# A change to a kernel

A Trainium2 kernel in raw Bass. Each change is traced through the code before it is run; then its result is given, and at the end why.

## The inputs

From the reference program:

~~~python
kernel_name = 'mk_prb_d2_jaxref_r8_4517a7'
~~~

The reference program's inputs, by name, type and shape:

~~~text
L0_attn_h: float32 [16, 256, 128]
L0_attn_Wqvk: float32 [128, 384]
L0_attn_Wo: float32 [128, 128]
L0_ffn_router_w: float32 [8, 128]
L0_ffn_router_b: float32 [8]
L0_ffn_W: float32 [8, 128, 256]
L0_ffn_V: float32 [8, 128, 256]
L0_ffn_W_out: float32 [8, 256, 128]
L1_attn_Wq: float32 [8, 16, 16]
L1_attn_Wk: float32 [8, 16, 16]
L1_attn_Wv: float32 [8, 16, 16]
L1_attn_W1: float32 [128, 128]
L1_attn_W2: float32 [128, 128]
L1_attn_gn_w: float32 [128]
L1_attn_gn_b: float32 [128]
L1_ffn_Wr: float32 [128, 8]
L1_ffn_br: float32 [8]
L1_ffn_W1: float32 [8, 128, 512]
L1_ffn_b1: float32 [8, 512]
L1_ffn_W2: float32 [8, 512, 128]
L1_ffn_b2: float32 [8, 128]
~~~

## The kernel

This version passes the check below. Parts that the changes do not touch are left out, as marked.

~~~python
from contextlib import ExitStack
import concourse.bass as bass
from concourse import mybir
F32 = mybir.dt.float32
F32R = mybir.dt.float32r
BF16 = mybir.dt.bfloat16
U32 = mybir.dt.uint32
ALU = mybir.AluOpType
ACT = mybir.ActivationFunctionType
AX = mybir.AxisListType
ds = bass.ds
P = 128
B, S, D = 16, 256, 128
N = B * S
NT = N // P
TB = S // P
EPS = 1e-5
H0, HD0 = 16, 8
H1, HD1 = 8, 16
E = 8
# ... lines 21 to 27 left out
GH = 4
# ... lines 29 to 32 left out
RING = 8
PAIRS = RING // 2
R0 = 9 * HD0
# ... lines 36 to 43 left out
def build(nc, a, out):
    ctx = ExitStack()
    with ctx:
        def sb(name, shape, dt=F32, where=ctx):
            return where.enter_context(nc.sbuf_tensor(name, shape, dt))
        def sem(name):
            return ctx.enter_context(nc.semaphore(name))
# ... lines 51 to 65 left out
        before = sb("before", [P, P], BF16)
        ones_h = sb("ones_h", [P, P], BF16)
        moments = sb("moments", [P, NT, 2])
# ... lines 69 to 74 stand in the diff
        w2_a = sb("w2_a", [P, D])
# ... lines 76 to 89 left out
        logits0 = sb("logits0", [P, NT, E], where=era)
# ... lines 91 to 96 left out
        w_up = sb("w_up", [P, E, 2, FH0], where=era)
        w_dn = sb("w_dn", [P, E, 2, D], where=era)
        picked = sb("picked", [P, 2, NT, E], where=era)
        r_a = sb("r_a", [P, 2, NT, E], where=era)
        r_b = sb("r_b", [P, 2, NT, E], where=era)
        r_s = sb("r_s", [P, 8, 2, NT], where=era)
        rank = sb("rank", [P, NT, E], where=era)
        chosen = sb("chosen", [P, NT, E], BF16, where=era)
# ... lines 105 to 123 left out
        q_st = sb("q_st", [P, PAIRS, 2 * GH, S], BF16, where=era)
        k_st = sb("k_st", [P, PAIRS, 2 * GH, S], BF16, where=era)
        with ExitStack() as part:
# ... lines 127 to 131 left out
            qk_p = sb("qk_p", [P, 4, 2, 3, S], BF16, where=part)
            qk_rest = sb("qk_rest", [P, 2, 2, S], where=part)
# ... lines 134 to 142 left out
        w_raw = sb("w_raw", [P, 2, FH1], where=era)
        gT = sb("gT", [P, 2 * P], where=era)
        with ExitStack() as part:
            logits1 = sb("logits1", [P, NT, E], where=part)
# ... lines 147 to 152 stand in the diff
                qk1_s = sb("qk1_s", [P, 2, 2, S], where=sub)
                qk1_rest = sb("qk1_rest", [P, 2, 2, S], where=sub)
# ... lines 155 to 162 stand in the diff
                ret = sb("ret", [P, 4, TB, D], where=sub)
                sq = sb("sq", [P, 2, TB, D], where=sub)
                ss1, sd1, rs1 = (sb(n, [P, 2, TB, H1], where=sub) for n in ("ss1", "sd1", "rs1"))
# ... lines 166 to 175 stand in the diff
            f = sb("f", [P, 4, BLK], where=part)
            f_h = sb("f_h", [P, 4, BLK], where=part)
            f_l = sb("f_l", [P, 4, BLK], where=part)
            gate_b = sb("gate_b", [P, E, BLK], where=part)
# ... lines 180 to 182 left out
        ps = ctx.enter_context(nc.psum_tensor("ps", [P, 8, 512], F32))
        x_in = [sem(f"x_in{c}") for c in range(len(ARRIVE) - 1)]
        w_in, late_in = sem("w_in"), sem("late_in")
        zeroed = sem("zeroed")
# ... lines 187 to 189 left out
        var_ready = sem("var_ready")
# ... lines 191 to 196 stand in the diff
        v_mm = sem("v_mm")
        qk_mm, qk_hi, qk_res, qk_mid, qk_lo = (sem(n) for n in ("qk_mm", "qk_hi", "qk_res", "qk_mid", "qk_lo"))
        v_put, lg_put = sem("v_put"), sem("lg_put")
        qk_stored = [sem(f"qk_stored{v}") for v in range(4)]
        stack_in = [sem(f"stack_in{r}") for r in range(PAIRS)]
        s_done, max_done, mtr_done, mneg_done = sem("s_done"), sem("max_done"), sem("mtr_done"), sem("mneg_done")
# ... lines 203 to 212 left out
        routed, counted, indexed, pick_d, pick_e = (sem(n) for n in ("routed", "counted", "indexed", "pick_d", "pick_e"))
        gathered = [sem(f"gathered{u}") for u in range(2)]
        x1_half = sem("x1_half")
        xh_put, xl_put = sem("xh_put"), sem("xl_put")
        p1_mm = sem("p1_mm")
        qk1_mm, qk1_scaled, qk1_hi, qk1_res, qk1_mid, qk1_lo = (
            sem(n) for n in ("qk1_mm", "qk1_scaled", "qk1_hi", "qk1_res", "qk1_mid", "qk1_lo"))
        qk1_stored = [sem(f"qk1_stored{v}") for v in range(4)]
        v1_put, sg_put, lg1_put, sg_done = (sem(n) for n in ("v1_put", "sg_put", "lg1_put", "sg_done"))
# ... lines 222 to 229 left out
        raw_in = [sem(f"raw_in{u}") for u in range(2)]
        w1_hi, w1_lo, w2_hi, w2_lo = (sem(n) for n in ("w1_hi", "w1_lo", "w2_hi", "w2_lo"))
        h_mm, f_done, f_hi, y_mm, yv, summed, acc_turned, x2_done = (
# ... lines 233 to 239 stand in the diff
        def plus(g, k): return g[0], g[1] + k
        def at(g, size): return g[1] % size
        def known(g): return isinstance(g[0], int)
# ... lines 243 to 265 left out
        def wait_kept(eng, times):
            for v in range(4):
                eng.wait_ge(kept[v], times * 16 * B // 4)
# ... lines 269 to 276 left out
        def run_sequences(eng, step, peel=0):
            for b in range(peel):
                step(b, b % 4)
            with eng.Fori(peel // 4, B // 4 - 1) as ii:
                for v in range(4):
                    step(ii * 4 + v, v)
            for b in range(B - 4, B):
                step(b, b % 4)
        def filled(b, v, each):
            return b // 4 * each if isinstance(b, int) else (b - v) * (each // 4)
        def more(b, k):
            return not isinstance(b, int) or b + k < B
# ... lines 289 to 300 left out
        def ps_qk(u): return ps[:, 4 * u + 1, :]
        def ps_v(u): return ps[:, 4 * u + 3, 0:TB * (D + E)].rearrange("p (t c) -> p t c", t=TB)
        def ps_s(c): return ps[:, c, :]
        def ps_st(c): return ps[:, 3 + c, :]
# ... lines 305 to 310 stand in the diff
            for c, part_in in enumerate(x_in):
                tiles = slice(ARRIVE[c] * TB, ARRIVE[c + 1] * TB)
                sp.dma_start(x[:, tiles, :], a["h"][:, tiles, :]).then_inc(part_in, 16)
            for dst, name in ((tables[:, :, :], "tables"), (rank_e[:, :, :], "rank_e"), (w_o[:, :], "w_o"),
                              (w1_raw[:, :], "w1_raw"), (upto[:, :], "upto"), (w2_a[:, :], "w2_a"), (gn_w[:, :], "gn_w"),
                              (gn_b[:, :], "gn_b"), (rb1[:, :], "rb1"), (b1[:, :], "b1"), (b2[:, :], "b2")):
                sp.dma_start(dst, a[name]).then_inc(late_in, 16)
            def keep_parts(b, v):
# ... lines 319 to 324 stand in the diff
            for b in range(3):
                keep_xn(b, b)
            def keep0(b, v):
# ... lines 328 to 344 stand in the diff
                sp.dma_start(q_st[R0:R0 + 1, r // 2, (r % 2) * GH:(r % 2) * GH + GH, :]
# ... lines 346 to 352 left out
            def bring_back(b, u):
# ... lines 354 to 357 left out
                sp.dma_start(den[:, :], o_heads[ds(b, 1), :, HD0, :].rearrange("o h (a t) -> (o h) a t", t=S * H0 // P)).then_inc(den_in, 16)
                sp.dma_start(wv_ring[:, u, :], o_heads[ds(b, 1), :, 0:HD0, :].rearrange("o h d t -> (o h) d t")).then_inc(wv_in[u], 16)
            def keep_inverse(b):
                sp.wait_ge(rden_done, b + 1)
                sp.dma_start(rden_rows[ds(b, 1)].rearrange("o h (a t) -> (o h) a t", t=S * H0 // P), rden[:, :]).then_inc(rden_out, 16)
            def spread_inverse(b, u):
# ... lines 364 to 372 stand in the diff
                move_max((0, n))
            def slot(g, late=False):
                if within(plus(g, 2), G0):
                    move_max(plus(g, 2))
                if g[1] % 2 == 0 and past(g, 2):
                    move_out(plus(g, -1))
                k, u = g[1] % GPB0, g[1] // GPB0 % 2
                if k == 2 and past(g, 6):
# ... lines 381 to 394 left out
            keep_inverse(B - 1)
# ... lines 396 to 401 stand in the diff
                  .then_inc(qk1_stored[v], 16)
            def keep_x(b, v):
                sp.wait_ge(xl_put, b + 1 + CREDIT)
# ... lines 405 to 419 stand in the diff
                sp.dma_start(q1_st[0:2 * rows, r, :, :].rearrange("p h t -> p (h t)"),
                             src.unsqueeze(0).broadcast_to([2, rows, H1 * S])).then_inc(stack1_in[r], 16)
                sp.dma_start(q1_st[2 * rows:R1, r, :, :].rearrange("p h t -> p (h t)"), src[0:R1 - 2 * rows]).then_inc(stack1_in[r], 16)
                for j, parts in enumerate((3, 3, 2)):
# ... lines 424 to 431 stand in the diff
                    sp.wait_ge(s1_done, num(g) + 1)
                    load_sequence(div(far, 2), at(far, RING) // 2)
                if g[1] % 4 == 3 and past(g, 7) and within(plus(g, 8), G1 + 7):
# ... lines 435 to 444 stand in the diff
                load_raw("w2_e", u, u)
# ... lines 446 to 476 left out
        def _(pool):
# ... lines 478 to 497 left out
            def put_values(b, u):
                for t in range(TB):
                    last = nc.gpsimd.tensor_copy(v_ring[:, u, t, :, 0:HD0],
                                                 v_all[:, ds(b * TB + t, 1), :, :].rearrange("p o h d -> p (o h) d"))
                last.then_inc(v_here, 1)
            pool.wait_ge(v_put, B)
            for u in range(2):
                put_values(u, u)
            def scatter(k):
                for t in range(k * NT // 8, (k + 1) * NT // 8):
                    for c in range(2):
                        pool.indirect_dma_start(out=x_slots, out_offset=bass.IndirectOffsetOnAxis(ap=slot_in[:, c, t:t + 1], axis=0),
                                                in_=xn[:, t, :], in_offset=None, bounds_check=SLOTS - 1, oob_is_err=False)\
                            .then_inc(scattered, 16)
# ... lines 512 to 518 left out
                            .then_inc(gathered[k % 2], 16)
            pool.wait_ge(indexed, 2)
# ... lines 521 to 533 stand in the diff
                    pool.wait_ge(y_put, E)
# ... lines 535 to 540 left out
            def last_parts(b, v):
# ... lines 542 to 557 stand in the diff
            def step(b, u):
                if more(b, 2):
# ... lines 560 to 612 left out
        def _(act):
            for dst, name in ((ident[:, :], "ident"), (w_q[:, :], "w_q"), (w_k[:, :], "w_k"), (w_vr[:, :], "w_vr"), (rb0[:, :], "rb0")):
                act.dma_start(dst, a[name]).then_inc(w_in, 16)
            def deviation(b, v):
                act.wait_ge(var_ready, b + 1)
                nc.scalar.activation(std[:, v * TB:(v + 1) * TB], var[:, v * TB:(v + 1) * TB], ACT.Sqrt).then_inc(std_ready, 1)
            def middle_parts(b, v):
                act.wait_ge(qk_res, b + 1 + CREDIT)
                nc.scalar.activation(qk_p[:, v, :, 1, :], qk_rest[:, v % 2, :, :], ACT.Copy).then_inc(qk_mid, 1)
            def turn_x(b, u):
                act.wait_ge(tr_done, b + 1)
                act.wait_ge(v_mm, b + 1)
# ... lines 625 to 630 stand in the diff
                act.wait_ge(qk_mm, b + 1)
                act.wait_ge(qk_stored[v], filled(b, v, 16) + 16)
                nc.scalar.activation(qk_p[:, v, :, 0, :], ps_qk(u).rearrange("p (c t) -> p c t", c=2), ACT.Copy).then_inc(qk_hi, 1)
                if more(b, 2):
# ... lines 635 to 648 stand in the diff
                act.wait_ge(mtr_done, num(g) + 1)
                if past(g, 4):
                    act.wait_ge(mrow_in[at(g, 4)], div(g, 4) * 16)
                nc.scalar.activation(m_neg[:, at(g, 4), :], ps_m, ACT.Copy, scale=-1.0).then_inc(mneg_done, 1)
# ... lines 653 to 697 left out
            run_slots(act, G0, slot, middle, peel=2)
            evacuate((0, G0 - 1))
            for b in range(B - 3, B):
# ... lines 701 to 706 stand in the diff
                act.wait_ge(kept[v], filled(b, v, 16) + 16 * B // 4)
                nc.scalar.activation(r32(xr[:, v, 0, :]), ps_t1(v % 2), ACT.Copy).then_inc(xh_put, 1)
# ... lines 709 to 715 stand in the diff
                act.wait_ge(qk1_scaled, b + 1 + CREDIT)
                act.wait_ge(qk1_stored[v], filled(b, v, 16) + 16)
# ... lines 718 to 732 stand in the diff
                nc.scalar.activation(ret[:, g[1] // 2 % 4, :, g[1] % 2 * GH * HD1:(g[1] % 2 + 1) * GH * HD1]
                                     .rearrange("p t (h d) -> p t h d", h=GH),
                                     heads, ACT.Copy)
# ... lines 736 to 740 left out
            def evacuate1(g):
                act.wait_ge(pv1_done, num(g) + 1)
# ... lines 743 to 754 stand in the diff
                    if past(g, 9):
                        act.wait_ge(rden_done, B + b - 1)
                    nc.scalar.activation(sd1[:, half_ring(g, 5), :, :], ss1[:, half_ring(g, 5), :, :], ACT.Sqrt,
                                         bias=eps[:, 0:1], scale=1.0 / HD1).then_inc(sd_done, 1)
# ... lines 759 to 777 left out
                if b is not None:
# ... lines 779 to 781 left out
                    nc.scalar.activation(zT[:, half_ring(g, 7), :], ps_zt, ACT.Copy).then_inc(zt_put, 1)
                if g[1] % 4 == 2 and within(g, G1):
# ... lines 784 to 791 stand in the diff
                for m in range(UNITS):
# ... lines 793 to 800 left out
        def _(dve):
# ... lines 802 to 804 left out
            def variance_of(b, v):
# ... lines 806 to 809 left out
                nc.vector.tensor_scalar(var[:, v * TB:(v + 1) * TB], mom0[:, v, :, 1], EPS, None, ALU.add).then_inc(var_ready, 1)
            def scale_of(b, v):
                dve.wait_ge(std_ready, b + 1)
                nc.vector.reciprocal(rstd[:, v * TB:(v + 1) * TB], std[:, v * TB:(v + 1) * TB]).then_inc(rstd_ready, 1)
            def normalise0(b, v):
                dve.wait_ge(rstd_ready, b + 1)
# ... lines 816 to 837 stand in the diff
                    normalise0(b + 3, (v + 3) % 4)
                if more(b, 4):
                    variance_of(b + 4, v)
                if isinstance(b, int) and b == B - 4:
                    dve.wait_ge(late_in, 11 * 16)
                    for dst, src in ((ident_h, ident[:, :]), (mask_qk, tables[:, 0, :]), (mask_kq, tables[:, 1, :]), (before, tables[:, 2, :])):
                        nc.vector.tensor_copy(dst[:, :], src).then_inc(consts_ready, 1)
                    nc.vector.memset(ps[:, 6, :], 0.0).then_inc(consts_ready, 1)
            for first in (0, 2):
# ... lines 847 to 850 left out
                for b in range(first, min(first + 2, 3)):
                    scale_of(b, b)
# ... lines 853 to 858 stand in the diff
                instruction.then_inc(routed, 1)
# ... lines 860 to 884 stand in the diff
                for e in range(E):
                    scan = nc.vector.tensor_tensor_scan(so_far[:, :, e], ones_t[:, :], totals[:, :, e], 0.0, ALU.mult, ALU.add)
                then(scan)
# ... lines 888 to 900 left out
            def index_out():
# ... lines 902 to 905 left out
                nc.vector.tensor_scalar(slot_out[:, :, :], row, float(SLOTS), None, ALU.add).then_inc(indexed, 1)
            def row_max(g):
                dve.wait_ge(s_done, num(g) + 1)
                if past(g, 2):
                    dve.wait_ge(mtr_done, num(g) - 1)
# ... lines 911 to 928 stand in the diff
                if g[1] % GPB0 == 3 and past(g, 11):
# ... lines 930 to 995 left out
            for t in range(NT):
                nc.vector.bn_aggr(moments[:, t, :], stats1[:, t, :]).then_inc(moments_done, 1)
            dve.wait_ge(moments_done, 2 * NT)
            nc.vector.tensor_scalar(var[:, :], moments[:, :, 1], EPS, None, ALU.add).then_inc(var_ready, 1)
# ... lines 1000 to 1010 stand in the diff
            normalise(0, 0)
            normalise(1, 1)
            dve.wait_ge(tr_done, B + 1)
            normalise(2, 0)
# ... lines 1015 to 1020 stand in the diff
                dve.wait_ge(qk1_res, b + 1)
                nc.vector.tensor_tensor(qk1_s[:, u, :, :], ps_qk1(u).rearrange("p (c t) -> p c t", c=2), gam[:, :, :], ALU.mult).then_inc(qk1_scaled, 1)
                dve.wait_ge(v1_put, 2 * b + 2)
# ... lines 1024 to 1040 stand in the diff
                if within(g, G1):
                    dve.wait_ge(s1_done, num(g) + 1)
# ... lines 1043 to 1055 left out
                if b is not None:
# ... lines 1057 to 1062 left out
                    nc.vector.tensor_tensor(z[:, v, :, :].rearrange("p t (h d) -> p t h d", h=H1),
                                            ret[:, (g[1] - 5) // 2 % 4, :, :].rearrange("p t (h d) -> p t h d", h=H1),
                                            rs1[:, v, :, :].unsqueeze(3).broadcast_to([P, TB, H1, HD1]), ALU.mult).then_inc(z_a, 1)
                b, v = due(g, 8), half_ring(g, 8)
                if b is not None:
# ... lines 1068 to 1085 stand in the diff
                last = nc.vector.tensor_tensor(order[:, :, j:E, j], p1[:, :, j:j + 1].broadcast_to([P, NT, E - j]), p1[:, :, j:E], ALU.is_ge)
                if j == E - 1:
                    last.then_inc(gates_done, 1)
# ... lines 1089 to 1141 left out
        def _(pe):
# ... lines 1143 to 1147 left out
            def products0(b, v):
# ... lines 1149 to 1157 left out
                last.then_inc(v_mm, 1)
# ... lines 1159 to 1161 left out
            transposes0(0, 0)
# ... lines 1163 to 1174 stand in the diff
                if r % 2 == 0:
                    pe.wait_ge(stack_in[r // 2], div(g, RING) * 64 + 64)
# ... lines 1177 to 1213 left out
            def weigh(g):
# ... lines 1215 to 1226 left out
                for h in range(GH):
                    last = nc.tensor.matmul(ps_o[32 * h:32 * h + 2 * HD0, P:S], v_ring[:, u, 1, k * GH + h, :],
# ... lines 1229 to 1234 stand in the diff
                    turn_max((0, n - 1))
# ... lines 1236 to 1241 stand in the diff
                if g[1] % GPB0 == 2 and past(g, 14):
# ... lines 1243 to 1246 left out
            def attention_out(b, u):
                pe.wait_ge(wvn_done, b + 1)
                for t in range(TB):
                    last = nc.tensor.matmul(ps_at[:, t * P:(t + 1) * P], wvn[:, u, t * P:(t + 1) * P], w_o[:, :], start=True, stop=True)
                last.then_inc(wo_mm, 1)
            def middle():
                n = MIDDLE * RING
                pe.wait_ge(late_in, 13 * 16)
                pe.wait_ge(expert_rows, 16)
                pe.wait_ge(max_done, n + 3)
                pe.wait_ge(exp_done, n)
                for c in range(SLOTS // P):
                    last = nc.tensor.transpose(ps[:, c // 4, c % 4 * P:(c % 4 + 1) * P], xg[:, c, :], ident[:, :])
# ... lines 1260 to 1288 left out
            for b in range(B - 3, B):
# ... lines 1290 to 1296 stand in the diff
                last.then_inc(tr_done, 1)
            def three(dst, lhs, rhs):
                for k, (i, j) in enumerate(((0, 0), (1, 0), (0, 1))):
# ... lines 1300 to 1334 left out
            def weigh1(g):
                u, half = at(g, RING) // 2 % 2, g[1] % 2
# ... lines 1337 to 1497 left out
~~~

## The check

Each version is built for the chip and then run in the instruction-level simulator with its race detector on. The run must end, and the outputs must be finite and agree with the reference within bounds. A version can fail by a data race, a semaphore race, a deadlock, NaN or inf, wrong values, a read of memory that it has not written, or a refusal by the build. The simulator fills memory that was never written with NaN and refuses most reads of bytes that still belong to an earlier tile.

## Change 1, to the kernel above

~~~diff
--- before.py
+++ after.py
@@ -69,6 +69,7 @@
         var = sb("var", [P, NT])
         std = sb("std", [P, NT])
         rstd = sb("rstd", [P, NT])
+        shift = sb("shift", [P, NT])
         w1_raw = sb("w1_raw", [P, 2 * P + PROJ1])
         w1_qk = [sb(f"w1_qk_{i}", [P, 2 * P]) for i in ("hi", "lo")]
         w1_p = [sb(f"w1_p_{i}", [P, PROJ1]) for i in ("hi", "lo")]
@@ -147,6 +148,12 @@
             gam = sb("gam", [P, 2, S], where=part)
             v1 = sb("v1", [P, NT, H1, HD1], where=part)
             sg = sb("sg", [P, NT, D], where=part)
+            q1_st = sb("q1_st", [P, PAIRS, H1, S], BF16, where=part)
+            k1_st = sb("k1_st", [P, PAIRS, H1, S], BF16, where=part)
+            p1 = sb("p1", [P, NT, E], where=part)
+            p1_s = sb("p1_s", [P, 3, NT], where=part)
+            p1_x = sb("p1_x", [P, 2, NT, E], where=part)
+            order = sb("order", [P, NT, E, E], where=part)
             with ExitStack() as sub:
                 xn1_ring = sb("xn1_ring", [P, 2, TB, D], where=sub)
                 xr = sb("xr", [P, 4, 2, S], where=sub)
@@ -155,8 +162,6 @@
                 qk1_p = sb("qk1_p", [P, 4, 2, 3, S], BF16, where=sub)
                 sig1 = sb("sig1", [P, 2, TB, D], where=sub)
             with ExitStack() as sub:
-                q1_st = sb("q1_st", [P, PAIRS, H1, S], BF16, where=sub)
-                k1_st = sb("k1_st", [P, PAIRS, H1, S], BF16, where=sub)
                 sc = sb("sc", [P, 2, 3, 512], where=sub)
                 o1_ring = sb("o1_ring", [P, 2, S], where=sub)
                 v1_ring = sb("v1_ring", [P, 2, TB, H1, HD1], where=sub)
@@ -166,10 +171,6 @@
                 z = sb("z", [P, 2, TB, D], where=sub)
                 zT = sb("zT", [P, 2, S], where=sub)
                 at1_ring = sb("at1_ring", [P, 2, TB, D], where=sub)
-                p1 = sb("p1", [P, NT, E], where=sub)
-                p1_s = sb("p1_s", [P, 3, NT], where=sub)
-                p1_x = sb("p1_x", [P, 2, NT, E], where=sub)
-                order = sb("order", [P, NT, E, E], where=sub)
         with ExitStack() as part:
             w2_h = sb("w2_h", [P, E, FH1], where=part)
             w2_l = sb("w2_l", [P, E, FH1], where=part)
@@ -191,6 +192,7 @@
         std_ready = sem("std_ready")
         rstd_ready = sem("rstd_ready")
         xn_ready = sem("xn_ready")
+        xn_second = sem("xn_second")
         kept = [sem(f"kept{v}") for v in range(4)]
         tr_done = sem("tr_done")
         xT_done = sem("xT_done")
@@ -233,7 +235,7 @@
             sem(n) for n in ("h_mm", "f_done", "f_hi", "y_mm", "yv", "summed", "acc_turned", "x2_done"))
         f_lo = [sem("f_lo_even"), sem("f_lo_odd")]
         CREDIT = 2
-        credits = [qk_res, qk_lo, v_mm, lg_put, xl_put, qk1_scaled, qk1_res, qk1_lo, p1_mm, lg1_put, sg_done]
+        credits = [qk_res, qk_lo, v_mm, lg_put, xl_put, qk1_scaled, qk1_res, qk1_lo, p1_mm, lg1_put, sg_put]
         block = ctx.enter_context(nc.Block())
         def num(g): return g[0] * RING + g[1]
         def div(g, by): return g[0] * (RING // by) + g[1] // by
@@ -305,6 +307,7 @@
         ps_o = ps[:, 6, 0:S]
         ps_at = ps[:, 6, S:2 * S]
         ps_m = ps[0:2 * GH, 7, 0:P]
+        def ps_count(n): return ps[:, 6 + n, S:2 * S]
         qk_rows = qk_parts.rearrange("b c i (d a h) t -> b c (i d) a (h t)", d=HD0, a=2)
         @block.sync
         def _(sp):
@@ -319,6 +322,14 @@
                 sp.wait_ge(qk_lo, b + 1 + CREDIT)
                 sp.dma_start(qk_parts[ds(b, 1)].rearrange("o c i p t -> p (o c i) t"), qk_p[:, v, :, :, :].rearrange("p c i t -> p (c i) t"))\
                   .then_inc(qk_stored[v], 16)
+            def load_pair(b, half, r):
+                src = qk_rows[ds(b, 1), 0, :, half].rearrange("o r c -> (o r) c")
+                sp.dma_start(q_st[0:R0, r, :, :].rearrange("p h t -> p (h t)"), src.unsqueeze(0).broadcast_to([3, 3 * HD0, 2 * GH * S]))\
+                  .then_inc(stack_in[r], 16)
+                for j in range(3):
+                    src = qk_rows[ds(b, 1), 1, j * HD0:(j + 1) * HD0, half].rearrange("o d c -> (o d) c")
+                    sp.dma_start(k_st[j * 3 * HD0:(j + 1) * 3 * HD0, r, :, :].rearrange("p h t -> p (h t)"),
+                                 src.unsqueeze(0).broadcast_to([3, HD0, 2 * GH * S])).then_inc(stack_in[r], 16)
             def keep_xn(b, v):
                 sp.wait_ge(xn_ready, (b + 1) * TB)
                 sp.dma_start(xn[:, ds(b * TB, TB), :], xn_ring[:, v, :, :]).then_inc(kept[v], 16)
@@ -328,17 +339,14 @@
                 if more(b, 3):
                     keep_xn(b + 3, (v + 3) % 4)
                 keep_parts(b, v)
+                if isinstance(b, int) and b >= B - PAIRS:
+                    p = b - (B - PAIRS)
+                    sp.wait_ge(zeroed, 6)
+                    sp.wait_ge(qk_stored[p // 2], 32)
+                    load_pair(p // 2, p % 2, p)
             run_sequences(sp, keep0)
             for v in range(4):
                 sp.wait_ge(qk_stored[v], 16 * (B // 4 + 1))
-            def load_pair(b, half, r):
-                src = qk_rows[ds(b, 1), 0, :, half].rearrange("o r c -> (o r) c")
-                sp.dma_start(q_st[0:R0, r, :, :].rearrange("p h t -> p (h t)"), src.unsqueeze(0).broadcast_to([3, 3 * HD0, 2 * GH * S]))\
-                  .then_inc(stack_in[r], 16)
-                for j in range(3):
-                    src = qk_rows[ds(b, 1), 1, j * HD0:(j + 1) * HD0, half].rearrange("o d c -> (o d) c")
-                    sp.dma_start(k_st[j * 3 * HD0:(j + 1) * 3 * HD0, r, :, :].rearrange("p h t -> p (h t)"),
-                                 src.unsqueeze(0).broadcast_to([3, HD0, 2 * GH * S])).then_inc(stack_in[r], 16)
             def move_max(g):
                 r = at(g, RING)
                 sp.wait_ge(mneg_done, num(g) + 1)
@@ -364,9 +372,6 @@
                 sp.wait_ge(rden_out, b * 16 + 16)
                 sp.dma_start(rden_ring[:, u, :], rden_rows[ds(b, 1)].rearrange("o h t -> (o h) t").unsqueeze(1).broadcast_to([H0, HD0, S]))\
                   .then_inc(wv_in[u], 16)
-            sp.wait_ge(zeroed, 6)
-            for p in range(PAIRS):
-                load_pair(p // 2, p % 2, p)
             sp.dma_start(w_up[:, :, :, :], a["w_up"]).then_inc(late_in, 16)
             sp.dma_start(w_dn[:, :, :, :], a["w_dn"]).then_inc(late_in, 16)
             for n in range(2):
@@ -396,6 +401,10 @@
             spread_inverse(B - 1, 1)
             sp.wait_ge(x1_done, 8)
             sp.dma_start(gam[:, :, :], a["gam"]).then_inc(late_in, 16)
+            def load_raw(name, e, u):
+                sp.dma_start(w_raw[:, u, :], a[name][:, ds(e, 1), :].rearrange("p o f -> p (o f)")).then_inc(raw_in[u], 16)
+            for u in range(2):
+                load_raw("w1_e", u, u)
             def keep_parts1(b, v):
                 sp.wait_ge(qk1_lo, b + 1 + CREDIT)
                 sp.dma_start(qk_parts[ds(b, 1)].rearrange("o c i p t -> p (o c i) t"), qk1_p[:, v, :, :, :].rearrange("p c i t -> p (c i) t"))\
@@ -405,15 +414,6 @@
                 sp.dma_start(x_hl[:, :, ds(b * S, S)], xr[:, v, :, :]).then_inc(kept[v], 16)
             for b in range(2):
                 keep_x(b, b)
-            def keep1(b, v):
-                if more(b, 2):
-                    keep_x(b + 2, (v + 2) % 4)
-                keep_parts1(b, v)
-            run_sequences(sp, keep1)
-            for v in range(4):
-                sp.wait_ge(qk1_stored[v], 16 * (B // 4 + 1))
-            wait_kept(sp, 2)
-            sp.wait_ge(sg_done, B + CREDIT)
             qk1_rows = qk_parts.rearrange("b c i (d h) t -> b c (i d) (h t)", d=HD1)
             def load_sequence(b, r):
                 src, rows = qk1_rows[ds(b, 1), 0].rearrange("o r c -> (o r) c"), 3 * HD1
@@ -424,8 +424,16 @@
                     src = qk1_rows[ds(b, 1), 1, j * HD1:(j + 1) * HD1].rearrange("o d c -> (o d) c")
                     sp.dma_start(k1_st[j * rows:j * rows + parts * HD1, r, :, :].rearrange("p h t -> p (h t)"),
                                  src.unsqueeze(0).broadcast_to([parts, HD1, H1 * S])).then_inc(stack1_in[r], 16)
-            for b in range(PAIRS):
-                load_sequence(b, b)
+            def keep1(b, v):
+                if more(b, 2):
+                    keep_x(b + 2, (v + 2) % 4)
+                keep_parts1(b, v)
+                if isinstance(b, int) and b >= B - PAIRS:
+                    sp.wait_ge(qk1_stored[v], 32)
+                    load_sequence(b - (B - PAIRS), v)
+            run_sequences(sp, keep1)
+            for v in range(4):
+                sp.wait_ge(qk1_stored[v], 16 * (B // 4 + 1))
             def slot(g, late=False):
                 if g[1] % 2 == 1 and within(plus(g, 7), G1):
                     far = plus(g, 7)
@@ -435,10 +443,6 @@
                     e = div(plus(g, 1), 4)
                     sp.wait_ge(w1_lo, e - 1)
                     load_raw("w1_e", e, g[1] // 4 % 2 ^ 1)
-            def load_raw(name, e, u):
-                sp.dma_start(w_raw[:, u, :], a[name][:, ds(e, 1), :].rearrange("p o f -> p (o f)")).then_inc(raw_in[u], 16)
-            for u in range(2):
-                load_raw("w1_e", u, u)
             run_slots(sp, G1, slot)
             for u in range(2):
                 sp.wait_ge(w1_lo, E - 1 + u)
@@ -521,13 +525,14 @@
             pool.wait_ge(scattered, 32)
             wait_kept(pool, 1)
             scatter(0)
+            scatter(1)
             for b in range(B - 1):
                 if b + 2 < B:
                     pool.wait_ge(pv_done, (b + 1) * GPB0)
                     put_values(b + 2, b % 2)
-                if b < 7:
-                    scatter(b + 1)
-                if b == 6:
+                if b < 6:
+                    scatter(b + 2)
+                if b == 5:
                     pool.wait_ge(scattered, 32 + 16 * 2 * NT)
                     pool.dma_start(xg, x_slots.rearrange("(c p) d -> p c d", p=P)).then_inc(expert_rows, 16)
                 if b == 8:
@@ -542,16 +547,14 @@
                 u = v % 2
                 pool.wait_ge(qk1_mid, b + 1)
                 nc.gpsimd.tensor_tensor(qk1_p[:, v, :, 2, :], qk1_rest[:, u, :, :], qk1_p[:, v, :, 1, :], ALU.subtract).then_inc(qk1_lo, 1)
-                pool.wait_ge(sg_put, b + 1)
+                pool.wait_ge(sg_put, b + 1 + CREDIT)
                 nc.gpsimd.tensor_tensor(sg[:, ds(b * TB, TB), :], sg[:, ds(b * TB, TB), :],
                                         gn_b[:, :].unsqueeze(1).broadcast_to([P, TB, D]), ALU.add).then_inc(sg_done, 1)
             run_sequences(pool, last_parts)
             def values(b, u):
                 nc.gpsimd.tensor_copy(v1_ring[:, u, :, :, :], v1[:, ds(b * TB, TB), :, :]).then_inc(v1_here, 1)
             pool.wait_ge(v1_put, 2 * B)
-            pool.wait_ge(sg_done, B + CREDIT)
-            for v in range(4):
-                pool.wait_ge(qk1_stored[v], 16 * (B // 4 + 1))
+            pool.wait_ge(sg_done, B)
             wait_kept(pool, 2)
             for u in range(2):
                 values(u, u)
@@ -625,6 +628,8 @@
                 nc.scalar.activation(xT[:, u, :], ps_t(u), ACT.Copy).then_inc(xT_done, 1)
             def parts0(b, v):
                 u = v % 2
+                if more(b, 3):
+                    deviation(b + 3, (v + 3) % 4)
                 act.wait_ge(v_mm, b + 1 + CREDIT)
                 nc.scalar.activation(v_all[:, ds(b * TB, TB), :, :].rearrange("p t h d -> p t (h d)"),
                                      ps_v(u)[:, :, 0:D], ACT.Copy).then_inc(v_put, 1)
@@ -635,14 +640,11 @@
                     turn_x(b + 2, u)
                 if not isinstance(b, int) or b >= 1:
                     middle_parts(b - 1, (v - 1) % 4)
-                if more(b, 4):
-                    deviation(b + 4, v)
             deviation(0, 0)
             deviation(1, 1)
             turn_x(0, 0)
             turn_x(1, 1)
             deviation(2, 2)
-            deviation(3, 3)
             run_sequences(act, parts0, peel=4)
             middle_parts(B - 1, 3)
             def negate_max(g):
@@ -701,6 +703,13 @@
                 put_attention(b, b % 2)
             act.wait_ge(var_ready, B + 1)
             nc.scalar.activation(std[:, :], var[:, :], ACT.Sqrt).then_inc(std_ready, 1)
+            def middle_parts1(b, v):
+                act.wait_ge(qk1_res, b + 1 + CREDIT)
+                nc.scalar.activation(qk1_p[:, v, :, 1, :], qk1_rest[:, v % 2, :, :], ACT.Copy).then_inc(qk1_mid, 1)
+            def normalise(b, u):
+                t = b * TB + 1
+                nc.scalar.activation(xn1_ring[:, u, 1, :], x[:, ds(t, 1), :].rearrange("p o c -> p (o c)"), ACT.Identity,
+                                     bias=shift[:, ds(t, 1)], scale=rstd[:, ds(t, 1)]).then_inc(xn_second, 1)
             def high_x(b, v):
                 act.wait_ge(tr_done, B + b + 1)
                 act.wait_ge(p1_mm, b + 1)
@@ -709,7 +718,7 @@
             def parts(b, v):
                 u = v % 2
                 act.wait_ge(p1_mm, b + 1 + CREDIT)
-                act.wait_ge(sg_done, b + 1)
+                act.wait_ge(sg_put, b + 1)
                 nc.scalar.activation(sig1[:, u, :, :], p1_both(u)[:, :, D:2 * D], ACT.Sigmoid).then_inc(v1_put, 1)
                 nc.scalar.activation(v1[:, ds(b * TB, TB), :, :].rearrange("p t h d -> p t (h d)"), p1_both(u)[:, :, 0:D], ACT.Copy)\
                     .then_inc(v1_put, 1)
@@ -718,15 +727,26 @@
                 nc.scalar.activation(qk1_p[:, v, :, 0, :], qk1_s[:, u, :, :], ACT.Copy).then_inc(qk1_hi, 1)
                 if more(b, 2):
                     high_x(b + 2, (v + 2) % 4)
-                act.wait_ge(qk1_res, b + 1 + CREDIT)
-                nc.scalar.activation(qk1_p[:, v, :, 1, :], qk1_rest[:, u, :, :], ACT.Copy).then_inc(qk1_mid, 1)
+                if more(b, 3):
+                    act.wait_ge(tr_done, B + b + 2)
+                    normalise(b + 3, 1 - u)
+                if not isinstance(b, int) or b >= 1:
+                    middle_parts1(b - 1, (v - 1) % 4)
             act.wait_ge(std_ready, B + 1)
             nc.scalar.activation(warm[:, :], std[:, 0:1], ACT.Sigmoid)
+            act.wait_ge(rstd_ready, B + 2)
+            normalise(0, 0)
+            normalise(1, 1)
             high_x(0, 0)
+            normalise(2, 0)
             high_x(1, 1)
-            run_sequences(act, parts)
+            run_sequences(act, parts, peel=4)
+            middle_parts1(B - 1, 3)
             def put_heads(g):
                 heads = ps_r1.rearrange("p (t h r) -> p t h r", t=TB, h=GH)[:, :, :, 0:HD1]
+                if known(g) and num(g) == 0:
+                    for v in range(4):
+                        act.wait_ge(qk1_stored[v], 16 * (B // 4 + 1))
                 act.wait_ge(turned1, num(g) + 1)
                 if past(g, 8):
                     act.wait_ge(z_a, div(g, 2) - 3)
@@ -743,12 +763,13 @@
                 if past(g, 2):
                     act.wait_ge(turned1, num(g) - 1)
                 nc.scalar.activation(o1_ring[:, at(g, 2), :], ps_o1, ACT.Copy).then_inc(o1_evac, 1)
-            for v in range(4):
-                act.wait_ge(qk1_stored[v], 16 * (B // 4 + 1))
             wait_kept(act, 2)
             act.wait_ge(lg1_put, B + CREDIT)
             def slot(g, late=False):
                 u = at(g, 2)
+                if known(g) and num(g) == 1:
+                    act.wait_ge(pick_d, 2)
+                    nc.scalar.activation(p1_x[:, 1, :, :], p1_x[:, 0, :, :], ACT.Exp).then_inc(pick_e, 1)
                 b = due(g, 5)
                 if b is not None:
                     act.wait_ge(ss_done, b + 1)
@@ -784,8 +805,6 @@
                     e, v = div(g, 4), g[1] // 4 % 2
                     act.wait_ge(raw_in[v], div(g, RING) * 16 + 16)
                     nc.scalar.activation(r32(w1_h[:, ds(e, 1), :].rearrange("p o f -> p (o f)")), w_raw[:, v, :], ACT.Copy).then_inc(w1_hi, 1)
-            act.wait_ge(pick_d, 2)
-            nc.scalar.activation(p1_x[:, 1, :, :], p1_x[:, 0, :, :], ACT.Exp).then_inc(pick_e, 1)
             run_slots(act, G1, slot, tail=TAIL1)
             act.wait_ge(x_attn, 2 * B)
             def body(j):
@@ -816,22 +835,23 @@
                 for t in range(TB):
                     nc.vector.tensor_scalar(xn_ring[:, v, t, :], x[:, ds(b * TB + t, 1), :].rearrange("p o c -> p (o c)"),
                                             mom0[:, v, t, 0:1], rstd[:, v * TB + t:v * TB + t + 1], ALU.subtract, ALU.mult).then_inc(xn_ready, 1)
-            def parts0(b, v):
-                u = v % 2
+            def rest0(b, v):
                 dve.wait_ge(qk_hi, b + 1)
                 dve.wait_ge(qk_lo, b + 1)
-                nc.vector.tensor_tensor(qk_rest[:, u, :, :], ps_qk(u).rearrange("p (c t) -> p c t", c=2), qk_p[:, v, :, 0, :], ALU.subtract)\
+                nc.vector.tensor_tensor(qk_rest[:, v % 2, :, :], ps_qk(v % 2).rearrange("p (c t) -> p c t", c=2), qk_p[:, v, :, 0, :], ALU.subtract)\
                     .then_inc(qk_res, 1)
-                if more(b, 3):
-                    scale_of(b + 3, (v + 3) % 4)
+            def parts0(b, v):
+                if not isinstance(b, int) or b >= 1:
+                    rest0(b - 1, (v - 1) % 4)
                 dve.wait_ge(v_put, b + 1)
-                nc.vector.tensor_tensor(logits0[:, ds(b * TB, TB), :], ps_v(u)[:, :, D:D + E],
+                nc.vector.tensor_tensor(logits0[:, ds(b * TB, TB), :], ps_v(v % 2)[:, :, D:D + E],
                                         rb0[:, :].unsqueeze(1).broadcast_to([P, TB, E]), ALU.add).then_inc(lg_put, 1)
                 if isinstance(b, int) and b in (0, 3):
                     dve.wait_ge(x_in[2 + b // 3], 16)
                 if more(b, 4):
                     moments_of(b + 4, v)
                 if more(b, 3):
+                    scale_of(b + 3, (v + 3) % 4)
                     if not isinstance(b, int) or b >= 1:
                         dve.wait_ge(tr_done, b)
                         dve.wait_ge(kept[(v + 3) % 4], filled(b + 3, (v + 3) % 4, 16))
@@ -853,6 +873,7 @@
                     normalise0(b, b)
             dve.wait_ge(w_in, 5 * 16)
             run_sequences(dve, parts0, peel=4)
+            rest0(B - 1, 3)
             step = [0]
             def then(instruction):
                 step[0] += 1
@@ -860,25 +881,28 @@
                 dve.wait_ge(routed, step[0])
             by_expert = [P, NT, E]
             dve.wait_ge(lg_put, B + CREDIT)
-            left = logits0
-            for c in range(2):
+            def mark_best(c):
+                left = r_b[:, 0, :, :] if c else logits0[:, :, :]
+                if c:
+                    then(nc.vector.scalar_tensor_tensor(out=left, in0=picked[:, 0, :, :], scalar=-3e38, in1=logits0[:, :, :],
+                                                        op0=ALU.mult, op1=ALU.add))
                 best = r_s[:, 2 + c, 0, :]
-                then(nc.vector.tensor_reduce(best, left[:, :, :], AX.X, ALU.max))
-                then(nc.vector.tensor_tensor(r_a[:, 0, :, :], left[:, :, :], best.unsqueeze(2).broadcast_to(by_expert), ALU.is_equal))
+                then(nc.vector.tensor_reduce(best, left, AX.X, ALU.max))
+                then(nc.vector.tensor_tensor(r_a[:, 0, :, :], left, best.unsqueeze(2).broadcast_to(by_expert), ALU.is_equal))
+            def pick_first(c):
                 then(nc.vector.tensor_tensor(r_a[:, 1, :, :], r_a[:, 0, :, :], rank_e[:, 1, :].unsqueeze(1).broadcast_to(by_expert), ALU.mult))
                 then(nc.vector.tensor_reduce(r_s[:, 4, 0, :], r_a[:, 1, :, :], AX.X, ALU.max))
-                then(nc.vector.tensor_tensor(picked[:, c, :, :], r_a[:, 1, :, :], r_s[:, 4, 0, :].unsqueeze(2).broadcast_to(by_expert), ALU.is_equal))
-                if c == 0:
-                    left = r_b[:, 0, :, :]
-                    then(nc.vector.scalar_tensor_tensor(out=left, in0=picked[:, 0, :, :], scalar=-3e38, in1=logits0[:, :, :],
-                                                        op0=ALU.mult, op1=ALU.add))
-            nc.vector.tensor_tensor(chosen[:, :, :], picked[:, 0, :, :], picked[:, 1, :, :], ALU.add).then_inc(counted, 1)
-            nc.vector.tensor_tensor(r_s[:, 0, 0, :], r_s[:, 3, 0, :], r_s[:, 2, 0, :], ALU.subtract).then_inc(pick_d, 1)
-            dve.wait_ge(counted, 2)
+                last = nc.vector.tensor_tensor(picked[:, c, :, :], r_a[:, 1, :, :], r_s[:, 4, 0, :].unsqueeze(2).broadcast_to(by_expert), ALU.is_equal)
+                then(last)
+                if c:
+                    nc.vector.tensor_tensor(chosen[:, :, :], picked[:, 0, :, :], picked[:, 1, :, :], ALU.add).then_inc(counted, 1)
+                    nc.vector.tensor_tensor(r_s[:, 0, 0, :], r_s[:, 3, 0, :], r_s[:, 2, 0, :], ALU.subtract).then_inc(pick_d, 1)
             ahead, totals, so_far = r_b[:, 0, :, :], r_a[:, 0, :, :], r_a[:, 1, :, :]
-            for n, dst in enumerate((ahead, totals)):
-                last = nc.vector.tensor_copy(dst, ps[:, 0, n * NT * E:(n + 1) * NT * E].rearrange("p (t e) -> p t e", e=E))
-            last.then_inc(counted, 1)
+            def take_counts():
+                dve.wait_ge(counted, 2)
+                for n, dst in enumerate((ahead, totals)):
+                    last = nc.vector.tensor_copy(dst, ps_count(n).rearrange("p (t e) -> p t e", e=E))
+                last.then_inc(counted, 1)
             place, expert, full, row, keep = (r_s[:, k, :, :] for k in (3, 4, 5, 6, 7))
             def count_ahead():
                 dve.wait_ge(counted, 3)
@@ -911,18 +935,26 @@
                 nc.vector.tensor_reduce(m8[:, at(g, 2), :, 0], ps_s(0).rearrange("p (h k) -> p h k", h=GH), AX.X, ALU.max)
                 nc.vector.tensor_reduce(m8[:, at(g, 2), :, 1], ps[:, 1:3, :].rearrange("p c (h k) -> p (c h) k", h=2),
                                         AX.X, ALU.max).then_inc(max_done, 1)
-            for n in range(3):
-                row_max((0, n))
+            row_max((0, 0))
+            mark_best(0)
+            row_max((0, 1))
+            pick_first(0)
+            row_max((0, 2))
+            mark_best(1)
             def slot(g, late=False):
                 if within(plus(g, 3), G0):
                     row_max(plus(g, 3))
                 if known(g) and num(g) == 0:
+                    pick_first(1)
+                if known(g) and num(g) == 1:
+                    take_counts()
+                if known(g) and num(g) == 2:
                     count_ahead()
-                if known(g) and num(g) == 1:
+                if known(g) and num(g) == 3:
                     pick_places()
-                if known(g) and num(g) == 2:
+                if known(g) and num(g) == 4:
                     index_in()
-                if known(g) and num(g) == 3:
+                if known(g) and num(g) == 5:
                     index_out()
                 if g[1] % GPB0 == 3 and past(g, 7):
                     invert(div(plus(g, -7), GPB0))
@@ -1000,11 +1032,12 @@
             dve.wait_ge(std_ready, B + 1)
             nc.vector.reciprocal(rstd[:, :], std[:, :]).then_inc(rstd_ready, 1)
             dve.wait_ge(rstd_ready, B + 1)
+            nc.vector.scalar_tensor_tensor(out=shift[:, :], in0=moments[:, :, 0], scalar=-1.0, in1=rstd[:, :],
+                                           op0=ALU.mult, op1=ALU.mult).then_inc(rstd_ready, 1)
             def normalise(b, u):
-                for v in range(TB):
-                    t = b * TB + v
-                    nc.vector.tensor_scalar(xn1_ring[:, u, v, :], x[:, ds(t, 1), :].rearrange("p o c -> p (o c)"),
-                                            moments[:, ds(t, 1), 0], rstd[:, ds(t, 1)], ALU.subtract, ALU.mult).then_inc(xn_ready, 1)
+                t = b * TB
+                nc.vector.tensor_scalar(xn1_ring[:, u, 0, :], x[:, ds(t, 1), :].rearrange("p o c -> p (o c)"),
+                                        moments[:, ds(t, 1), 0], rstd[:, ds(t, 1)], ALU.subtract, ALU.mult).then_inc(xn_ready, 1)
             def low_x(b, v):
                 dve.wait_ge(xh_put, b + 1)
                 nc.vector.tensor_tensor(r32(xr[:, v, 1, :]), ps_t1(v % 2), xr[:, v, 0, :], ALU.subtract).then_inc(xl_put, 1)
@@ -1015,6 +1048,10 @@
             low_x(0, 0)
             low_x(1, 1)
             dve.wait_ge(late_in, 14 * 16)
+            def rest1(b, v):
+                dve.wait_ge(qk1_hi, b + 1)
+                dve.wait_ge(qk1_lo, b + 1)
+                nc.vector.tensor_tensor(qk1_rest[:, v % 2, :, :], qk1_s[:, v % 2, :, :], qk1_p[:, v, :, 0, :], ALU.subtract).then_inc(qk1_res, 1)
             def parts(b, v):
                 u = v % 2
                 dve.wait_ge(qk1_mm, b + 1)
@@ -1024,17 +1061,15 @@
                 nc.vector.tensor_tensor(sg[:, ds(b * TB, TB), :], p1_both(u)[:, :, D:2 * D], sig1[:, u, :, :], ALU.mult).then_inc(sg_put, 1)
                 nc.vector.tensor_tensor(logits1[:, ds(b * TB, TB), :], p1_both(u)[:, :, 2 * D:PROJ1],
                                         rb1[:, :].unsqueeze(1).broadcast_to([P, TB, E]), ALU.add).then_inc(lg1_put, 1)
-                dve.wait_ge(qk1_hi, b + 1)
-                dve.wait_ge(qk1_lo, b + 1)
-                nc.vector.tensor_tensor(qk1_rest[:, u, :, :], qk1_s[:, u, :, :], qk1_p[:, v, :, 0, :], ALU.subtract).then_inc(qk1_res, 1)
+                if not isinstance(b, int) or b >= 1:
+                    rest1(b - 1, (v - 1) % 4)
                 if more(b, 2):
                     low_x(b + 2, (v + 2) % 4)
                 if more(b, 3):
                     dve.wait_ge(tr_done, B + b + 2)
                     normalise(b + 3, 1 - u)
-            run_sequences(dve, parts)
-            for v in range(4):
-                dve.wait_ge(qk1_stored[v], 16 * (B // 4 + 1))
+            run_sequences(dve, parts, peel=4)
+            rest1(B - 1, 3)
             wait_kept(dve, 2)
             def slot(g, late=False):
                 u = at(g, 2)
@@ -1068,18 +1103,25 @@
                     dve.wait_ge(at_put, B + b + 1)
                     tiles = x[:, ds(b * TB, TB), :]
                     nc.vector.tensor_tensor(tiles, tiles, at1_ring[:, v, :, :], ALU.add).then_inc(x_attn, 1)
-                if known(g) and num(g) < E:
-                    compare(num(g))
+                if known(g) and num(g) == 0:
+                    less_max()
+                if known(g) and num(g) == 2:
+                    normalise_probs()
+                if known(g) and 3 <= num(g) < RING:
+                    for j in ((0, 1), (2, 3), (4, 5), (6,), (7,))[num(g) - 3]:
+                        compare(j)
                 if known(g) and num(g) == GATES - 3:
                     keep_experts()
-            dve.wait_ge(lg1_put, B + CREDIT)
-            then(nc.vector.tensor_reduce(p1_s[:, 0, :], logits1[:, :, :], AX.X, ALU.max))
-            nc.vector.tensor_tensor(p1_x[:, 0, :, :], logits1[:, :, :], p1_s[:, 0, :].unsqueeze(2).broadcast_to(by_expert), ALU.subtract)\
-                .then_inc(pick_d, 1)
-            dve.wait_ge(pick_e, 2)
-            then(nc.vector.tensor_reduce(p1_s[:, 1, :], p1_x[:, 1, :, :], AX.X, ALU.add))
-            then(nc.vector.reciprocal(p1_s[:, 2, :], p1_s[:, 1, :]))
-            then(nc.vector.tensor_tensor(p1[:, :, :], p1_x[:, 1, :, :], p1_s[:, 2, :].unsqueeze(2).broadcast_to(by_expert), ALU.mult))
+            def less_max():
+                dve.wait_ge(lg1_put, B + CREDIT)
+                then(nc.vector.tensor_reduce(p1_s[:, 0, :], logits1[:, :, :], AX.X, ALU.max))
+                nc.vector.tensor_tensor(p1_x[:, 0, :, :], logits1[:, :, :], p1_s[:, 0, :].unsqueeze(2).broadcast_to(by_expert), ALU.subtract)\
+                    .then_inc(pick_d, 1)
+            def normalise_probs():
+                dve.wait_ge(pick_e, 2)
+                then(nc.vector.tensor_reduce(p1_s[:, 1, :], p1_x[:, 1, :, :], AX.X, ALU.add))
+                then(nc.vector.reciprocal(p1_s[:, 2, :], p1_s[:, 1, :]))
+                then(nc.vector.tensor_tensor(p1[:, :, :], p1_x[:, 1, :, :], p1_s[:, 2, :].unsqueeze(2).broadcast_to(by_expert), ALU.mult))
             def compare(j):
                 if j:
                     nc.vector.tensor_tensor(order[:, :, 0:j, j], p1[:, :, j:j + 1].broadcast_to([P, NT, j]), p1[:, :, 0:j], ALU.is_gt)
@@ -1163,12 +1205,6 @@
             transposes0(1, 1)
             run_sequences(pe, products0)
             pe.wait_ge(consts_ready, 5)
-            pe.wait_ge(counted, 1)
-            for n, lhs in enumerate((before, ones_h)):
-                last = nc.tensor.matmul(ps[:, 0, n * NT * E:(n + 1) * NT * E], lhs[:, :], chosen[:, :, :].rearrange("p t e -> p (t e)"),
-                                        start=True, stop=True)
-            last.then_inc(counted, 1)
-            pe.wait_ge(counted, 3)
             def scores(g):
                 r = at(g, RING)
                 qs, ks = (st[:, r // 2, (r % 2) * GH:(r % 2) * GH + GH, :] for st in (q_st, k_st))
@@ -1229,6 +1265,11 @@
                                             probs[:, at(g, 2), 0, h * P:(h + 1) * P],
                                             start=False, stop=True, skip_group_check=True)
                 last.then_inc(pv_done, 1)
+            def count():
+                pe.wait_ge(counted, 1)
+                for n, lhs in enumerate((before, ones_h)):
+                    last = nc.tensor.matmul(ps_count(n), lhs[:, :], chosen[:, :, :].rearrange("p t e -> p (t e)"), start=True, stop=True)
+                last.then_inc(counted, 1)
             for n in range(3):
                 scores((0, n))
                 if n:
@@ -1236,6 +1277,8 @@
             def slot(g, late=False):
                 if within(plus(g, 3), G0):
                     scores(plus(g, 3))
+                if known(g) and num(g) == 1:
+                    count()
                 if within(plus(g, 2), G0):
                     turn_max(plus(g, 2))
                 scores_t(g)
@@ -1290,7 +1333,8 @@
                 attention_out(b, b % 2)
                 pe.wait_ge(at_put, b + 1)
             def transposes(b, u):
-                pe.wait_ge(xn_ready, (B + b + 1) * TB)
+                pe.wait_ge(xn_ready, B * TB + b + 1)
+                pe.wait_ge(xn_second, b + 1)
                 pe.wait_ge(xl_put, b + 1)
                 for t in range(TB):
                     last = nc.tensor.transpose(ps_t1(u)[:, t * P:(t + 1) * P], xn1_ring[:, u, t, :], ident[:, :])
~~~

### Trace

1. The hunks in order.
- SBUF: new `shift`; `q1_st`, `k1_st`, `p1`, `p1_s`, `p1_x`, `order` move from the second `sub` up to `part`.
- Semaphores: new `xn_second`; in `credits`, `sg_done` becomes `sg_put`.
- `ps_count(n)`: banks 6 and 7, columns 256:512.
- SP: `load_pair` and `load_sequence` run inside the last four sequence steps; `load_raw` is earlier; waits on kept and `sg_done` go.
- Pool: scatter shifts by one; `sg_put` and `sg_done` counts change; `qk1_stored` waits go.
- ACT: `deviation` moves to b+3; `normalise` takes tile 1; `middle_parts1` lags one step; the store wait moves to `put_heads`; the gate Exp moves to slot 1.
- DVE: `rest0` and `rest1` lag one step; routing and gates spread over slots; `shift` computed.
- PE: counts move to slot 1 and `pe.wait_ge(counted, 3)` goes; transposes wait on `xn_second`.

2. Space. The first `sub` is 2048+8192+4096+4096+12288+2048 = 32768 bytes. The second is now 12288+2048+2048+4096+2048+384+2048+2048+2048 = 29056. The moved buffers take 16384+16384+1024+384+2048+8192 = 44416. The moved buffers plus the larger sub go from 73472 to 77184, plus 128 for `shift`. The whole total cannot be formed, since many allocations are left out.

3. Aliases between the two subs. Relative to the sub start, `v1_ring` is 14336..16384, which is slot 0 of `qk1_rest`, not `qk1_p` (18432..30720). Can Pool write it without the store waits? Its last reads are ACT's `middle_parts1(14)`, covered by Pool's `qk1_mid` wait, and Pool's own `qk1_lo` subtract, ahead of `sg_done` on a strict FIFO. `pool.wait_ge(sg_done, B)` closes it.

4. `sc` (0..12288) covers `xn1_ring`, `xr` and `qk1_s` slot 0; `o1_ring` covers `qk1_s` slot 1. The last reader of slot 1 is `rest1(15)`; ACT's `middle_parts1(B - 1, 3)` waits `qk1_res` 18, which with credit 2 is all sixteen. `xr` is covered by `wait_kept(act, 2)` and `wait_kept(dve, 2)`. `ret` covers part of `qk1_p`, still read by store DMAs; `put_heads` waits all four `qk1_stored` at 80 when `num(g) == 0`. `sq` is written in `put_heads` too, and `ss1`, `z` and the rest derive from it and `ret`, so they inherit that wait.

5. Early loads. Does `qk1_stored[v] >= 32` identify store v? The semaphore starts at 16 (the final wait is 16*5). Store v+4 needs `qk1_hi` of v+4, and ACT waits for 32 before it. So DMAs on one semaphore never overlap, and 32 means sequence v landed. At b=12 sequence 0 is loaded, at b=15 sequence 3. Layer 0 loads sequences 0 and 1 at p=0..3 from `qk_stored[0]` and `[1]`, equally sound. If `zeroed` came late on Pool, `keep_xn(15)` and stores through 12 are already issued, so steps 12 to 15 can still finish.

6. Layer 0 pipeline. ACT step 0 runs `deviation(3)`; DVE step 0 then runs `scale_of(3)`, which waits `std_ready` 4. ACT step 5 waits `var_ready` 9, given by `variance_of(8)` in DVE step 4; that step needs only ACT's steps up to 4. `rest0(b-1)` needs `qk_lo >= b`, which with credit 2 is `lo(b-3)`, whose middle copy was in ACT step b-2. No cycle. At the end, `rest0(15)` feeds `middle_parts(15)`.

7. Layer 1 normalising. `shift` = (mean·-1)·rstd; ACT forms x·rstd+shift, equal to DVE's (x-mean)·rstd. DVE waits `rstd_ready` B+1 before reading rstd, and ACT waits B+2 before reading `shift`. Both operands are [P,1] SBUF values, legal for an ACTIVATE. `xn_ready` reaches 32+b+1 and `xn_second` b+1, matching the transposes. Slot reuse: ACT's `normalise(2,0)` follows `high_x(0)`, which waited `tr_done` B+1; later ones wait B+b+2, the transpose of b+1 in the same slot.

8. Sigmoid. ACT's `sg_put >= b+1` with credit 2 means product b-2 has read `sig1[u]`. Pool's `sg_put >= b+3` is product b. `sg_done` now ends at B, as Pool waits.

9. Gates. DVE slot 0 gives `pick_d` 2; ACT slot 1 gives `pick_e` 2; DVE slot 2 consumes it. Comparisons in slots 3..7 cover j=0..7. All these buffers now have storage apart from both subs. Scatter covers 0,1 and then 2..7 through b=5, so the total 32+16*64 before `xg` is unchanged.

10. Counts. `counted` goes 1 (chosen), 2 (PE), 3 (copies). DVE slot 0 produces chosen; PE slot 1 issues `scores(4)`, then `count()`; DVE slot 1 runs `row_max(4)`, then `take_counts`. No cycle appears. The width NT*E = 256 fits columns 256:512. The start flag clears bits over the bank, but PE runs no `weigh` call across `count()`, and `attention_out` already uses `start=True` in bank 6 between them.

11. Is bank 7 safe without the `counted` 3 wait? After `count()` PE issues `turn_max(3)` into `ps_m`, bank 7, columns 0:128, partitions 0:8, while DVE copies bank 6 and then bank 7 columns 256:512. No bytes overlap, yet the Trainium skill's PSUM page says different engines in one bank and quadrant collide if simultaneous. No printed line orders them. In time, the copy of bank 6 comes first, roughly 390 ns by the VectorE cost formula, while PE's small transpose follows the count directly; the next, `turn_max(4)`, lies behind `scores_t(1)` and `scores(5)`. ACT's `negate_max(3)` could read bank 7 near DVE's copy; its place in the ACT slot is left out. An overlap is possible rather than certain.

12. Bank 6 for `ps_count(0)`: the memset precedes through `consts_ready` 5, and later `attention_out` overwrites it only after many groups. The location of ACT's layer 0 `pick_d` wait is left out, so its order against `negate_max` is not judged.

13. Weighing. Byte-level orders, counts and credits all close; the riskiest access is DVE's copy of bank 7 in `take_counts` beside PE's `turn_max(3)`. Its bytes are disjoint, its data is ordered by `dve.wait_ge(counted, 2)`, and issue order makes an actual collision unlikely. A pass is forecast, with a bank conflict (B) as the main alternative.

Verdict before the run: it passes the check (chance of passing: 60 in 100).

### Result

The version failed with a data race.

~~~text
PsumBankConflict: PSUM bank conflict (core 0): PE WRITE(ps) and the earlier Activation READ(ps) both use PSUM bank 1, partitions 0-31, and nothing orders them: the earlier instruction is Activation instruction #80 and engine PE is only synchronized with Activation instructions through #78.
Prior Instruction I-2591 : ACT Activation wait:S[qk_stored2]>=64 out=[dt.bfloat16@qk_p_set+3072:[[6144, 128], [768, 2], [1, 256]]] in=[dt.float32@ps_set+512:[[4096, 128], [1, 512]], 0, 1, 0] func=ActivationFunctionType.Copy  update:S[qk_hi]++1
Current Instruction I-7162 :  PE Matmult out=[dt.float32@ps_set+640:[[4096, 128], [256, 2], [1, 128]]] in=[dt.bfloat16@mask_qk_set:[[128, 128], [0, 2], [1, 128]], dt.bfloat16@ident_h_set:[[128, 128], [1, 128]]] start_tensor_calc=True stop_tensor_calc=False tile_size=(128, 128) tile_position=(0, 0) 
~~~

## Trying a fix

The current instruction is PE's mask matmul of `scores`, at `ps_set+640`, in bank 1. The earlier one is ACT's `qk_hi` copy from `ps_set+512`, which is `ps_qk(0)`. Its `qk_p` offset 3072 is 2*1536, and `qk_stored2` 64 is 3*16+16, so it is b=14. The removed `pe.wait_ge(counted, 3)` stood behind DVE's last steps, and the stacks now arrive from step 12. PE therefore has to wait for `qk_res` and `lg_put`, whose last increments follow all ACT and DVE reads. Unless left-out lines already hold back its scores, Layer 1 has the same slip: SP's late waits no longer precede `load_sequence`, so `lg1_put` is awaited before its scores. `count()` also enters bank 7 with no wait for `negate_max(2)`, and step 11 left DVE's copies unordered with PE. Waits on `mneg_done` 3 and `counted` 3 close both sides.

~~~diff
--- before.py
+++ after.py
@@ -1206,4 +1206,6 @@
             run_sequences(pe, products0)
             pe.wait_ge(consts_ready, 5)
+            pe.wait_ge(qk_res, B + CREDIT)
+            pe.wait_ge(lg_put, B + CREDIT)
             def scores(g):
                 r = at(g, RING)
@@ -1268,7 +1270,9 @@
             def count():
                 pe.wait_ge(counted, 1)
+                pe.wait_ge(mneg_done, 3)
                 for n, lhs in enumerate((before, ones_h)):
                     last = nc.tensor.matmul(ps_count(n), lhs[:, :], chosen[:, :, :].rearrange("p t e -> p (t e)"), start=True, stop=True)
                 last.then_inc(counted, 1)
+                pe.wait_ge(counted, 3)
             for n in range(3):
                 scores((0, n))
@@ -1377,4 +1381,5 @@
                                                 start=True, stop=True)
                 last.then_inc(s1_done, 1)
+            pe.wait_ge(lg1_put, B + CREDIT)
             def weigh1(g):
                 u, half = at(g, RING) // 2 % 2, g[1] % 2
~~~

All final reads of the projection banks now precede either layer's scores. DVE reaches `take_counts` with `scores(4)` and `turn_max(2)` already issued, so waiting for `counted` 3 closes no cycle. The new risks are unseen places: the layer 1 products likely run above `weigh1`, and `negate_max(2)` likely needs nothing from PE's slot 1. No space changes. A further fault hidden by the early stop, in the moved loads or aliases, remains the main doubt. Chance of passing: 66 in 100.

The patched version passed the check.

The run confirms that these waits together remove the reported race and that the build and values hold; the patched version was not run on a chip. The patch cures the fault. `pe.wait_ge(counted, 3)` gives up the overlap of PE's slot 1 with the count copies. No run tested a hunk alone. "Layer 1 has the same slip" and the place above `weigh1` rest on left-out lines, so that wait may be more order than needed.

## Why change 1 failed

The rule is that two engines may use one PSUM bank and quadrant only if something orders them. The Trainium skill's PSUM page gives it: an overlap there raises `PSUM_COLLISION`, and colliding reads mostly get wrong data. Before the change, `chosen` followed every `qk_res`, and each of those followed its `qk_hi`. Here the bytes overlap as well, so a run on a chip could go wrong in that way (none is shown).

The trace in hindsight. No step visited the handover from `products0` to `scores`. Step 1 recorded that "`pe.wait_ge(counted, 3)` goes" and did not list `pe.wait_ge(counted, 1)`, which moved into `count()`, as a gate on `scores`. Steps 5 and 6 checked that loads landed and that no cycle existed, and did not ask what still held PE's first `scores` back until the tail of the sequences. `ps_qk(u)` and `ps_s(c)` share bank 1, and `consts_ready` is complete at b = B - 4, two steps before the copy of sequence 14.

Step 11 found a second unordered pair, DVE's copy beside `turn_max(3)` in bank 7, noted that nothing printed orders them and weighed it by timing; step 13 then discounted it as unlikely. No step set ACT's earlier `ps_m` read, in `negate_max(2)`, against `count()`. The patched version restores `pe.wait_ge(counted, 3)` and adds `pe.wait_ge(mneg_done, 3)`, though no run reported either pair. Step 13's claim that "Byte-level orders, counts and credits all close" was false, since the reported write and read share bytes and nothing orders them.

To carry over. When a wait is moved later to start a phase sooner, list every earlier PSUM read and write it ordered by transitivity and match their banks and quadrants against the new phase's own PSUM accesses. An estimate of durations does not order two engines on one bank.
